# A change to a kernel

A Trainium2 kernel in Tile for eight cores. Each change is traced through the code before it is run; then its result is given, and at the end why.

## The inputs

From the reference program:

~~~python
kernel_name = 'mk_seq_preln_d1_jaxref_r8_76c04f'
_drawn_inputs = setup_float32
def setup_float32(seed: int=0):
    np.random.seed(seed)
    _w = jnp.asarray
    def _L0_attn_setup():
        import jax, jax.numpy as jnp
        import numpy as np
        D_MODEL = 128
        H = 16
        DH = D_MODEL // H
        WIN = 7
        PAD = WIN // 2
        B, L = (2, 512)
        key = jax.random.key(0)
        ks = jax.random.split(key, 12)
        s = lambda k, shape: jax.random.normal(k, shape, dtype=jnp.float32) * 0.02
        return {'x': jax.random.normal(ks[0], (B, L, D_MODEL), dtype=jnp.float32), 'wq': s(ks[1], (D_MODEL, D_MODEL)), 'wk': s(ks[2], (D_MODEL, D_MODEL)), 'wv': s(ks[3], (D_MODEL, D_MODEL)), 'wo': s(ks[4], (D_MODEL, D_MODEL)), 'bo': s(ks[5], (D_MODEL,)), 'cw1': s(ks[6], (H, 32, 1)), 'cb1': s(ks[7], (H, 32)), 'cw2': s(ks[8], (H, 32, 32)), 'cb2': s(ks[9], (H, 32)), 'cw3': s(ks[10], (H, 1, 32)), 'cb3': s(ks[11], (H, 1))}
    _L0_attn_in = _L0_attn_setup()
    def _L0_ffn_setup():
        import jax, jax.numpy as jnp
        import numpy as np
        HIDDEN = 128
        FFN = 512
        NUM_EXPERTS = 8
        TOP_K = 2
        BATCH, SEQ = (2, 256)
        key = jax.random.key(0)
        ks = jax.random.split(key, 6)
        s_h = 1.0 / np.sqrt(HIDDEN)
        s_f = 1.0 / np.sqrt(FFN)
        return {'hidden_states': jax.random.normal(ks[0], (BATCH, SEQ, HIDDEN), jnp.float32), 'gate_w': jax.random.uniform(ks[1], (HIDDEN, NUM_EXPERTS), jnp.float32, -s_h, s_h), 'gate_b': jax.random.uniform(ks[2], (NUM_EXPERTS,), jnp.float32, -s_h, s_h), 'w1': jax.random.uniform(ks[3], (NUM_EXPERTS, HIDDEN, FFN), jnp.float32, -s_h, s_h), 'w3': jax.random.uniform(ks[4], (NUM_EXPERTS, HIDDEN, FFN), jnp.float32, -s_h, s_h), 'w2': jax.random.uniform(ks[5], (NUM_EXPERTS, FFN, HIDDEN), jnp.float32, -s_f, s_f)}
    _L0_ffn_in = _L0_ffn_setup()
    _d = {'L0_attn_x': _L0_attn_in['x'], 'L0_attn_wq': _L0_attn_in['wq'], 'L0_attn_wk': _L0_attn_in['wk'], 'L0_attn_wv': _L0_attn_in['wv'], 'L0_attn_wo': _L0_attn_in['wo'], 'L0_attn_bo': _L0_attn_in['bo'], 'L0_attn_cw1': _L0_attn_in['cw1'], 'L0_attn_cb1': _L0_attn_in['cb1'], 'L0_attn_cw2': _L0_attn_in['cw2'], 'L0_attn_cb2': _L0_attn_in['cb2'], 'L0_attn_cw3': _L0_attn_in['cw3'], 'L0_attn_cb3': _L0_attn_in['cb3'], 'L0_ffn_gate_w': _L0_ffn_in['gate_w'], 'L0_ffn_gate_b': _L0_ffn_in['gate_b'], 'L0_ffn_w1': _L0_ffn_in['w1'], 'L0_ffn_w3': _L0_ffn_in['w3'], 'L0_ffn_w2': _L0_ffn_in['w2']}
    _x0 = _d['L0_attn_x']
    _d['L0_attn_x'] = jax.random.normal(jax.random.fold_in(jax.random.key(0), 1), (4, 1024, 128), dtype=_x0.dtype)
    del _x0
    return _d
def setup_float32(seed=0):
    import zlib
    import numpy as np
    out = dict(_drawn_inputs(seed))
    spreads = {}
    factors = {'L0_attn_wq': 8.0,
     'L0_attn_wk': 8.0,
     'L0_attn_wv': 2.694,
     'L0_attn_cw1': 64.0,
     'L0_attn_cb1': 64.0,
     'L0_attn_cw2': 64.0,
     'L0_attn_cb2': 64.0,
     'L0_attn_cw3': 64.0,
     'L0_ffn_gate_b': 3.245,
     'L0_attn_cb3': 8.0}
    for name, (base, spread) in spreads.items():
        noise = np.random.default_rng([zlib.crc32(name.encode()), seed]).standard_normal(out[name].shape)
        drawn = base * np.exp(spread * noise) if base else spread * noise
        out[name] = jnp.asarray(drawn.astype(out[name].dtype))
    for name, factor in factors.items():
        out[name] = (out[name] * factor).astype(out[name].dtype)
    return out
def setup_inputs():
    return {k: jnp.asarray(v).astype(jnp.bfloat16) for k, v in setup_float32(0).items()}
~~~

## The kernel

This version passes the check below.

~~~python
from concourse import mybir
import concourse.bass as bass
from concourse.ap import AP
from concourse.libnrt import CoreAddress, get_dma_mask_from_physical, logical_to_physical_core_id
F32 = mybir.dt.float32
BF = mybir.dt.bfloat16
U32 = mybir.dt.uint32
ALU = mybir.AluOpType
ACTF = mybir.ActivationFunctionType
AX = mybir.AxisListType
ET = mybir.EngineType
P = 128
D = 128
H = 16
W = 7
T = 512
NE = 8
FF = 512
EPS = 1e-5
def input_shard_spec():
    return {"L0_attn_x": (("core_a", "core_b"), None, None)}
def win(tile_ap, start, n):
    base = tile_ap[:, start:start + n]
    return AP(base.tensor, base.offset, [list(base.ap[0]), [1, W], [1, n]])
def bc(ap, axis, n):
    a = ap.unsqueeze(axis)
    s = list(a.shape)
    s[axis] = n
    return a.to_broadcast(s)
def kernel(tc, ins, outs):
    nc = tc.nc
    out = outs[0]
    I = {k.replace("L0_attn_", "").replace("L0_ffn_", "f_"): v[(slice(None),) * len(v.shape)] for k, v in ins.items()}
    x = I["x"]
    V, S, G, PE, SP = nc.vector, nc.scalar, nc.gpsimd, nc.tensor, nc.sync
    from contextlib import ExitStack
    with ExitStack() as es:
        cst = es.enter_context(tc.sbuf_pool(name="cst", bufs=1))
        wk = es.enter_context(tc.sbuf_pool(name="wk", bufs=2))
        hp = es.enter_context(tc.sbuf_pool(name="hp", bufs=4))
        ps = es.enter_context(tc.tile_pool(name="ps", bufs=1, space=bass.MemoryType.PSUM))
        def sb(shape, dt, name):
            return cst.tile(shape, dt, name=name)
        def bank(b, shape, dt=F32):
            return ps.tile(shape, dt, name="bank%d" % b, tag="bank%d" % b)
        xs = [sb([P, 2, 2, D], BF, "xs%d" % c) for c in range(2)]
        xr = x[0].rearrange("(h c p j) d -> c p h (j d)", h=2, p=P, c=2)
        xh = sb([6, D], BF, "xh")
        wn = sb([P, 4, D], BF, "wn")
        cw2s = sb([P, 4, 32], BF, "cw2s")
        cw1s = sb([P, 4], BF, "cw1s")
        cb1s = sb([P, 4], BF, "cb1s")
        cb2s = sb([P, 4], BF, "cb2s")
        cw3s = sb([P, 4], BF, "cw3s")
        cb3s = sb([1, H], BF, "cb3s")
        bob = sb([1, D], BF, "bob")
        gws = sb([P, NE], BF, "gws")
        gbs = sb([1, NE], BF, "gbs")
        w1s = sb([P, NE, FF], BF, "w1s")
        w3s = sb([P, NE, FF], BF, "w3s")
        w2s = sb([P, NE, 4, D], BF, "w2s")
        for c in range(2):
            SP.dma_start(out=xs[c][:].rearrange("p h j d -> p h (j d)"), in_=xr[c])
        for i, k in enumerate(("wq", "wk")):
            SP.dma_start(out=wn[:, i], in_=I[k][:, :])
        SP.dma_start(out=xh[:], in_=x[0, 509:515, :])
        with nc.allow_non_contiguous_dma(reason="tiny"):
            SP.dma_start(out=cw1s[:], in_=I["cw1"].rearrange("(t h) j o -> (h j) (t o)", h=4))
            SP.dma_start(out=cb1s[:], in_=I["cb1"].rearrange("(t h) j -> (h j) t", h=4))
            SP.dma_start(out=cw2s[:], in_=I["cw2"].rearrange("(t h) j i -> (h j) t i", h=4))
        SP.dma_start(out=wn[:, 2], in_=I["wv"][:, :])
        with nc.allow_non_contiguous_dma(reason="tiny"):
            SP.dma_start(out=cb2s[:], in_=I["cb2"].rearrange("(t h) j -> (h j) t", h=4))
            SP.dma_start(out=cw3s[:], in_=I["cw3"].rearrange("(t h) o i -> (h i) (t o)", h=4))
        SP.dma_start(out=cb3s[:], in_=I["cb3"].rearrange("h o -> o h"))
        SP.dma_start(out=wn[:, 3], in_=I["wo"][:, :])
        SP.dma_start(out=bob[:], in_=I["bo"].unsqueeze(0))
        SP.dma_start(out=gws[:], in_=I["f_gate_w"][:, :])
        SP.dma_start(out=gbs[:], in_=I["f_gate_b"].unsqueeze(0))
        for e0, e1 in ((0, 2), (2, 4), (4, 6), (6, 8)):
            SP.dma_start(out=w1s[:, e0:e1], in_=I["f_w1"][e0:e1].rearrange("e d f -> d e f"))
            SP.dma_start(out=w3s[:, e0:e1], in_=I["f_w3"][e0:e1].rearrange("e d f -> d e f"))
            SP.dma_start(out=w2s[:, e0:e1].rearrange("p e c d -> p e (c d)"),
                         in_=I["f_w2"][e0:e1].rearrange("e (p c) d -> p e (c d)", c=4))
        def stats(dst, src, rows=P):
            st = wk.tile([P, 6], F32, name="lnst", bufs=4)
            V.bn_stats(st[:rows], src)
            V.bn_aggr(dst, st[:rows])
        def rstd(mv, n):
            rs = wk.tile([P, n], F32, name="lnrs%d" % n)
            G.tensor_scalar(rs[:], mv[:, :, 1], EPS, 1.0, ALU.add, ALU.mult)
            G.tensor_tensor(rs[:], rs[:], mhalf[:, 0:n], ALU.pow)
            return rs
        B = {}
        def lnapply(dst, src, mv, rs):
            return V.tensor_scalar(dst, src, mv, rs, ALU.subtract, ALU.mult)
        g1 = sb([P, 4, W], F32, "g1")
        h1c = sb([P, 4, W], BF, "h1c")
        g2 = sb([P, 4, W], F32, "g2")
        h2c = sb([P, 4, W], F32, "h2c")
        warm = sb([P, 1], F32, "warm")
        cw3m = sb([P, 4, 4], BF, "cw3m")
        gm = sb([P, W, 4, 4], BF, "gm")
        cmx = sb([P, H], F32, "cmx")
        cz = sb([P, W, H], F32, "cz")
        csum = sb([P, H], F32, "csum")
        conn2 = sb([P, 2, W, H], BF, "conn2")
        wT = sb([P, 4, D], BF, "wT")
        xnT = sb([P, T + 6], BF, "xnT")
        qT = sb([P, T], BF, "qT")
        kT = sb([P, T + 6], BF, "kT")
        vT = sb([P, T + 6], BF, "vT")
        xnh = sb([6, D], BF, "xnh")
        xn1 = [sb([P, 2, D], BF, "xn1%d" % c) for c in range(2)]
        utri = sb([P, P], BF, "utri")
        io8 = sb([P, NE], F32, "io8")
        iop = sb([P, 1], F32, "iop")
        io1 = sb([P, P, 4], BF, "io1")
        every = sb([P, 8, 2, 2, D], BF, "every")
        cc = es.enter_context(tc.collective(replica_groups=[list(range(8))], shared_outs=[every[:]], sems=2))
        of = out.rearrange("b s d -> (b s) d").rearrange("(r c p j) d -> c p r (j d)", p=P, r=8, c=2)
        def p_xn1(c):
            for j in range(2):
                lnapply(xn1[c][:, j], xs[c][:, bass.ds(B["halfv"], 1), j], mv1[:, 2 * c + j, 0:1], B["rs1", c][:, j:j + 1])
        def p_pt(c, b):
            B["p", c] = bank(b, [P, 2, P], BF)
            for j in range(2):
                PE.transpose(B["p", c][:, j], xn1[c][:, j], idb[:])
        def p_xnT(c, eng):
            eng(xnT[:, 3 + c * 256:3 + (c + 1) * 256].rearrange("d (p j) -> d j p", j=2), B["p", c][:])
        def p_mm(i, c, b):
            o, n = (3 + c * 256, 256) if i == 0 else (c * 259, 259)
            B["m", i, c] = bank(b, [P, n])
            PE.matmul(B["m", i, c][:], lhsT=wT[:, i], rhs=xnT[:, o:o + n], start=True, stop=True)
        def p_ev(i, c, eng):
            o, n = (c * 256, 256) if i == 0 else (c * 259, 259)
            eng((qT, kT, vT)[i][:, o:o + n], B["m", i, c][:])
        def pair(shape, dt, name):
            return [sb(shape, dt, "%s%d" % (name, c)) for c in range(2)]
        prod, ee, u2, fw = pair([P, W, 256], BF, "prod"), pair([P, 2, W, H], BF, "ee"), pair([P, 2, 2, W * H], BF, "u2"), pair([P, 2, W, H], BF, "fw")
        mx, z, den = pair([P, 2, H], F32, "mx"), pair([P, 2, W, H], F32, "z"), pair([P, 2, H], F32, "den")
        fwT, prod2 = pair([W * H, 256], BF, "fwT"), pair([P, W, 256], BF, "prod2")
        x2, xn2, xn2T, mv2 = pair([P, 2, D], F32, "x2"), pair([P, 2, D], BF, "xn2"), pair([P, 256], BF, "xn2T"), pair([P, 2, 2], F32, "mv2")
        m8, i8, oh, sel = pair([P, 2, 8], F32, "m8"), pair([P, 2, 8], U32, "i8"), pair([P, 2, 2, NE], BF, "oh"), pair([P, 2, NE], BF, "sel")
        posm, Gt, wsl = pair([P, 2, NE], BF, "posm"), pair([P, 2, 2, P, 4], BF, "Gt"), pair([P, NE], F32, "wsl")
        dr = [es.enter_context(tc.tile_pool(name="dr%d" % c, bufs=1, space=bass.MemoryType.DRAM)).tile([P, 2 * NE], BF, name="dr%d" % c) for c in range(2)]
        owt = pair([P, 2, 2, NE], F32, "owt")
        dl, th, ww, cw = pair([P, 2], F32, "dl"), pair([P, 2], F32, "th"), pair([P, 2, 2], F32, "ww"), pair([P, 2, NE], BF, "cw")
        xg, ysb, CT, mines = pair([P, NE, P], BF, "xg"), pair([P, NE, P], BF, "ysb"), pair([P, P, 2, NE], BF, "CT"), pair([P, 2, D], BF, "mine")
        def warm_pe(n, b, N=4):
            w_ = bank(b, [P, 4, P])
            for _ in range(n):
                PE.matmul(w_[:, 0:N], lhsT=ones[:], rhs=bc(ones[:], 1, N), start=True, stop=True)
        def s_prod(c, h, eng=V):
            t = c * 256 + h[0]
            n = h[1] - h[0]
            eng.tensor_tensor(prod[c][:, :, h[0]:h[1]], bc(qT[:, t:t + n], 1, W), win(kT, t, n), ALU.mult)
        def s_sc(c, j, b):
            if j == 0:
                B["sc", c] = bank(b, [P, 2, W, H])
            for w in range(W):
                PE.matmul(B["sc", c][:, j, w], lhsT=prod[c][:, w, j * P:(j + 1) * P], rhs=hB[:], start=True, stop=True)
        def s_mx(c):
            V.tensor_reduce(mx[c][:], B["sc", c][:].rearrange("p j w h -> p j h w"), AX.X, ALU.max)
        def s_z(c):
            V.tensor_tensor(z[c][:], B["sc", c][:], bc(mx[c][:], 2, W), ALU.subtract)
        def s_ee(c):
            S.activation(ee[c][:], z[c][:], ACTF.Exp, scale=float(8.0 ** -0.5))
        def s_u2(c):
            V.tensor_tensor(u2[c][:], bc(ee[c][:].rearrange("p j w h -> p j (w h)"), 1, 2), bc(conn2[:].rearrange("p k w h -> p k (w h)"), 2, 2), ALU.mult)
        def s_den(c):
            V.tensor_reduce(den[c][:], u2[c][:, 1].rearrange("p j (w h) -> p j h w", w=W), AX.X, ALU.add)
        def s_rec(c):
            V.reciprocal(den[c][:], den[c][:])
        def s_fw(c):
            V.tensor_tensor(fw[c][:], u2[c][:, 0].rearrange("p j (w h) -> p j w h", w=W), bc(den[c][:], 2, W), ALU.mult)
        def s_pft(c, b):
            B["pft", c] = bank(b, [W * H, 2, P], BF)
            for j in range(2):
                PE.transpose(B["pft", c][:, j], fw[c][:, j].rearrange("p w h -> p (w h)"), idb[:])
        def s_fwT(c):
            S.copy(fwT[c][:], B["pft", c][:].rearrange("q j p -> q (j p)"))
        def s_pa(c, b):
            B["pa", c] = bank(b, [P, 2, D])
            for j in range(2):
                PE.matmul(B["pa", c][:, j], lhsT=idb[:], rhs=xs[c][:, bass.ds(B["halfp"], 1), j], start=(j == 0), stop=False, skip_group_check=True)
                PE.matmul(B["pa", c][:, j], lhsT=ones[0:1, :], rhs=bob[:], start=False, stop=False, skip_group_check=True)
        def s_pf(c, g, b):
            B["pf", c, g] = bank(b, [P, 2, 256])
            for w in range(2 * g, min(2 * g + 2, W)):
                PE.matmul(B["pf", c, g][:, w - 2 * g], lhsT=esel[:, w], rhs=fwT[c][:], start=True, stop=True)
        def s_fx(c, g):
            n = min(2, W - 2 * g)
            fx = hp.tile([P, 2, 256], BF, name="fx")
            S.copy(fx[:, 0:n], B["pf", c, g][:, 0:n])
            B["pf", c, g] = fx
        def s_p2(c, g, eng=V):
            n = min(2, W - 2 * g)
            eng.tensor_tensor(prod2[c][:, 2 * g:2 * g + n], B["pf", c, g][:, 0:n], win(vT, c * 256, 256)[:, 2 * g:2 * g + n], ALU.mult)
        def s_proj(c, g, last=False):
            ws = range(2 * g, min(2 * g + 2, W))
            for w in ws:
                for j in range(2):
                    PE.matmul(B["pa", c][:, j], lhsT=prod2[c][:, w].rearrange("d (p j) -> d j p", j=2)[:, j], rhs=wT[:, 3], start=False, stop=(last and w == ws[-1]), skip_group_check=True)
        def s_stats(c):
            sts = [wk.tile([P, 6], F32, name="lnst", bufs=4) for _ in range(2)]
            for j in range(2):
                V.bn_stats(sts[j][:], B["pa", c][:, j])
            for j in range(2):
                V.bn_aggr(mv2[c][:, j], sts[j][:])
        def s_rstd(c):
            B["rs", c] = rstd(mv2[c], 2)
        def s_apply(c):
            for j in range(2):
                lnapply(xn2[c][:, j], B["pa", c][:, j], mv2[c][:, j, 0:1], B["rs", c][:, j:j + 1])
        def s_x2(c):
            S.copy(x2[c][:], B["pa", c][:])
        def s_pt(c, b):
            B["pt", c] = bank(b, [P, 2, P], BF)
            for j in range(2):
                PE.transpose(B["pt", c][:, j], xn2[c][:, j], idb[:])
        def s_xn2T(c):
            S.copy(xn2T[c][:], B["pt", c][:].rearrange("d j p -> d (j p)"))
        def s_pgb(c, b):
            B["pg", c] = bank(b, [P, 2, NE])
            PE.matmul(B["pg", c][:], lhsT=ones[0:1, :], rhs=bc(gbs[:], 1, 2), start=True, stop=False, skip_group_check=True)
        def s_pg(c):
            for j in range(2):
                PE.matmul(B["pg", c][:, j], lhsT=xn2T[c][:, j * P:(j + 1) * P], rhs=gws[:], start=False, stop=True, skip_group_check=True)
        def s_top(c):
            for j in range(2):
                V.max(m8[c][:, j], B["pg", c][:, j])
            for j in range(2):
                V.max_index(i8[c][:, j], m8[c][:, j], B["pg", c][:, j])
        def s_oh(c):
            V.tensor_tensor(oh[c][:], bc(bc(io8[:], 1, 2), 1, 2), bc(i8[c][:, :, 0:2].rearrange("p j k -> p k j"), 3, NE), ALU.is_equal)
        def s_sel(c):
            V.tensor_tensor(sel[c][:], oh[c][:, 0], oh[c][:, 1], ALU.add)
        def s_pp(c, b):
            pp = B["pp", c] = bank(b, [P, 2, NE])
            for l, j, i in ((utri, 0, 0), (ones, 1, 0), (utri, 1, 1)):
                for k in range(2):
                    PE.matmul(pp[:, j], lhsT=l[:], rhs=oh[c][:, k, i], start=(i == 0 and k == 0), stop=(i == j and k == 1))
        def s_posm(c):
            V.tensor_tensor(posm[c][:], B["pp", c][:], sel[c][:], ALU.mult)
        def s_G(c, q):
            V.tensor_tensor(Gt[c][:, q], bc(io1[:], 1, 2), bc(posm[c][:, :, 4 * q:4 * q + 4], 2, P), ALU.is_equal)
        def s_dl(c):
            G.tensor_tensor(dl[c][:], m8[c][:, :, 0], m8[c][:, :, 1], ALU.subtract)
        def s_th(c):
            S.activation(th[c][:], dl[c][:], ACTF.Tanh, scale=0.5)
        def s_cw(c):
            G.tensor_scalar(ww[c][:, 0], th[c][:], 0.5, 0.5, ALU.mult, ALU.add)
            G.tensor_scalar(ww[c][:, 1], th[c][:], -0.5, 0.5, ALU.mult, ALU.add)
            G.tensor_tensor(owt[c][:], oh[c][:], bc(ww[c][:], 3, NE), ALU.mult)
            G.tensor_tensor(cw[c][:], owt[c][:, 0], owt[c][:, 1], ALU.add)
        def s_bc(c):
            SP.dma_start(out=dr[c][:], in_=posm[c][:].rearrange("p j e -> p (j e)"))
            SP.dma_start(out=CT[c][:].rearrange("s p j e -> s (p j e)"), in_=dr[c][:].rearrange("p x -> (p x)").unsqueeze(0).to_broadcast([P, P * 2 * NE]))
        def s_eq(c):
            V.tensor_scalar(CT[c][:], CT[c][:], iop[:, 0:1], None, ALU.is_equal)
        def s_wsl(c, b):
            B["wsl", c] = bank(b, [P, NE])
            for e in range(NE):
                for j in range(2):
                    PE.matmul(B["wsl", c][:, e:e + 1], lhsT=Gt[c][:, e // 4, j, :, e % 4], rhs=cw[c][:, j, e:e + 1], start=(j == 0), stop=(j == 1))
        def s_wcp(c):
            V.tensor_copy(wsl[c][:], B["wsl", c][:])
        def s_px(c, q, b):
            B["px", c, q] = bank(b, [P, P, 4])
            for j in range(2):
                PE.matmul(B["px", c, q][:], lhsT=xn2[c][:, j], rhs=Gt[c][:, q, j], start=(j == 0), stop=(j == 1))
        def s_G2(c, q, h):
            V.tensor_tensor(Gt[c][:, q, :, :, 2 * h:2 * h + 2], bc(io1[:, :, 0:2], 1, 2), bc(posm[c][:, :, 4 * q + 2 * h:4 * q + 2 * h + 2], 2, P), ALU.is_equal)
        def s_px2(c, q, h, b):
            B["px", c, q, h] = bank(b, [P, P, 2])
            for j in range(2):
                PE.matmul(B["px", c, q, h][:], lhsT=xn2[c][:, j], rhs=Gt[c][:, q, j, :, 2 * h:2 * h + 2], start=(j == 0), stop=(j == 1))
        def s_xg2(c, q, h):
            S.copy(xg[c][:, 4 * q + 2 * h:4 * q + 2 * h + 2], B["px", c, q, h][:].rearrange("d s e -> d e s"))
        def s_xg(c, q):
            S.copy(xg[c][:, 4 * q:4 * q + 4], B["px", c, q][:].rearrange("d s e -> d e s"))
        def m_p1(k):
            c, e = k // NE, k % NE
            p1 = B["p1", k] = bank(k % 2, [P, 4, P])
            for f in range(4):
                PE.matmul(p1[:, f], lhsT=w1s[:, e].rearrange("d (p c) -> d c p", c=4)[:, f], rhs=xg[c][:, e], start=True, stop=True)
        def m_p3(k):
            c, e = k // NE, k % NE
            p3 = B["p3", k] = bank(2 + k % 2, [P, 4, P])
            for f in range(4):
                PE.matmul(p3[:, f], lhsT=w3s[:, e].rearrange("d (p c) -> d c p", c=4)[:, f], rhs=xg[c][:, e], start=True, stop=True)
        def m_s1(k, parts=1):
            B["s1", k] = hp.tile([P, 4, P], BF, name="s1")
            n = 4 // parts
            for f in range(0, 4, n):
                S.activation(B["s1", k][:, f:f + n], B["p1", k][:, f:f + n], ACTF.Silu)
        def m_hh(k, parts=1):
            B["hh", k] = hp.tile([P, 4, P], BF, name="hh")
            n = 4 // parts
            for f in range(0, 4, n):
                V.tensor_tensor(B["hh", k][:, f:f + n], B["s1", k][:, f:f + n], B["p3", k][:, f:f + n], ALU.mult)
        def m_down(k, b):
            c, e = k // NE, k % NE
            if e % 4 == 0 or k >= 14:
                B["ys", k // 4] = bank(b, [P, 4, P])
            for f in range(4):
                PE.matmul(B["ys", k // 4][:, e % 4], lhsT=B["hh", k][:, f], rhs=w2s[:, e, f], start=(f == 0), stop=(f == 3))
        def s_ysb(c, e0, e1):
            for e in range(e0, e1):
                S.activation(ysb[c][:, e], B["ys", 2 * c + e0 // 4][:, e % 4], ACTF.Copy, scale=wsl[c][:, e:e + 1])
        def s_ysg(c, e0, e1):
            S.copy(ysb[c][:, e0:e1], B["ys", 2 * c + e0 // 4][:, e0 % 4:(e1 - 1) % 4 + 1])
            G.tensor_tensor(ysb[c][:, e0:e1], ysb[c][:, e0:e1], bc(wsl[c][:, e0:e1], 2, P), ALU.mult)
        def s_yp(c, b):
            B["yp", c] = bank(b, [P, 2, D])
        def s_scat(c, e0, e1):
            for e in range(e0, e1):
                for j in range(2):
                    PE.matmul(B["yp", c][:, j], lhsT=CT[c][:, :, j, e], rhs=ysb[c][:, e], start=(e == 0 and j == 0), stop=(e == NE - 1), skip_group_check=True)
        def s_mine(c):
            V.tensor_tensor(mines[c][:], B["yp", c][:], x2[c][:], ALU.add)
        ordered = dict(engines={ET.PE, ET.Activation, ET.DVE, ET.Pool})
        def send(c):
            mine = mines[c]
            for arm in tc.SwitchCoreId([ET.Pool, ET.SP], n=128):
                r = arm.logical % 8
                base = arm.logical - r
                dst = logical_to_physical_core_id(base, 0)
                if r == 0:
                    if c == 0:
                        cc.wait_entry_barrier(synchronizes=[every[:]])
                    G.tensor_copy(every[:, 0, c], mine[:])
                    tot = sum(bin(get_dma_mask_from_physical(logical_to_physical_core_id(base + q, 0), dst)).count("1") for q in range(1, 8))
                    cc.wait_inc(cc.sems[c], tot, acquire=[every[:, :, c]])
                    SP.dma_start(out=of[c], in_=every[:, :, c].rearrange("p r j d -> p r (j d)"))
                else:
                    me = logical_to_physical_core_id(arm.logical, 0)
                    pa_ = CoreAddress.from_physical(dst)
                    cc.remote_dma(every[:, r, c], mine[:], remote_sem=cc.sems[c], pid=pa_.pnc, routing_id=pa_.rid,
                                  dma_engine_mask=get_dma_mask_from_physical(me, dst))
        A_, V_ = S.copy, V.tensor_copy
        with tc.manual_schedule(**ordered):
            ones = sb([P, P], BF, "ones")
            V.memset(ones[:], 1.0)
            esel = sb([W * H, W, P], BF, "esel")
            V.memset(esel[:].rearrange("q w d -> q (w d)"), 1.0)
            halfv = B["halfv"] = V.partition_id() % 2
            hmask = sb([6, 2], F32, "hmask")
            V.memset(hmask[:], 1.0)
            G.affine_select(out=hmask[:, 0:1], in_=hmask[:, 0:1], pattern=[[0, 1]], compare_op=ALU.is_ge, fill=0.0, base=-3, channel_multiplier=1)
            G.affine_select(out=hmask[:, 1:2], in_=hmask[:, 1:2], pattern=[[0, 1]], compare_op=ALU.is_ge, fill=0.0, base=2, channel_multiplier=-1)
            idb = sb([P, P], BF, "idb")
            G.affine_select(out=idb[:], in_=ones[:], pattern=[[-1, P]], compare_op=ALU.is_equal, fill=0.0, base=0, channel_multiplier=1)
            posi = sb([P, P], mybir.dt.int32, "posi")
            G.iota(posi[:], pattern=[[1, P]], base=0, channel_multiplier=0)
            hB = sb([P, H], BF, "hB")
            m4 = sb([P, 4], BF, "m4")
            G.affine_select(out=hB[:], in_=ones[:, 0:H], pattern=[[-8, H]], compare_op=ALU.is_ge, fill=0.0, base=0, channel_multiplier=1)
            G.affine_select(out=hB[:], in_=hB[:], pattern=[[8, H]], compare_op=ALU.is_ge, fill=0.0, base=7, channel_multiplier=-1)
            G.affine_select(out=m4[:], in_=ones[:, 0:4], pattern=[[-32, 4]], compare_op=ALU.is_ge, fill=0.0, base=0, channel_multiplier=1)
            G.affine_select(out=m4[:], in_=m4[:], pattern=[[32, 4]], compare_op=ALU.is_ge, fill=0.0, base=31, channel_multiplier=-1)
            tl = sb([P, 1], F32, "tl")
            S.activation(tl[:], ones[:, 0:1], ACTF.Gelu)
            mhalf = sb([P, 5], F32, "mhalf")
            V.memset(mhalf[:], -0.5)
            pos = sb([P, W], F32, "pos")
            hI = sb([6, 6], BF, "hI")
            bd = sb([P, 4, P], BF, "bd")
            V.memset(bd[:].rearrange("p a b -> p (a b)"), 0.0)
            mv1 = sb([P, 5, 2], F32, "mv1")
            V.memset(mv1[:], 1.0)
            V.tensor_scalar(pos[:], posi[:, 0:W], 1.0 / 6.0, None, ALU.mult)
            V.tensor_scalar(hI[:], idb[0:6, 0:6], hmask[:, bass.ds(halfv, 1)], None, ALU.mult)
            warm_pe(9, 4)
            B["halfp"] = PE.partition_id() % 2
            st1 = [wk.tile([P, 6], F32, name="st1", bufs=5) for _ in range(5)]
            for j in range(2):
                V.bn_stats(st1[j][:], xs[0][:, bass.ds(halfv, 1), j])
            for j in range(2):
                V.bn_aggr(mv1[:, j], st1[j][:])
            B["rs1", 0] = rstd(mv1[:, 0:2], 2)
            for j in range(2):
                V.bn_stats(st1[2 + j][:], xs[1][:, bass.ds(halfv, 1), j])
            V.bn_stats(st1[4][0:6], xh[:])
            for j in range(2):
                V.bn_aggr(mv1[:, 2 + j], st1[2 + j][:])
            V.bn_aggr(mv1[0:6, 4], st1[4][0:6])
            B["rs1", 1] = rstd(mv1[:, 2:5], 3)
            G.tensor_tensor(cw3m[:], bc(cw3s[:], 2, 4), bc(m4[:], 1, 4), ALU.mult)
            G.affine_select(out=esel[:].rearrange("q w (h d) -> q w h d", d=8), in_=esel[:].rearrange("q w (h d) -> q w h d", d=8),
                            pattern=[[-16, W], [-1, H], [0, 8]], compare_op=ALU.is_equal, fill=0.0, base=0, channel_multiplier=1)
            pw = bank(5, [P, 3, D], BF)
            for i in range(2):
                PE.transpose(pw[:, i], wn[:, i], idb[:])
            p_xn1(0)
            V.tensor_tensor(g1[:], bc(cw1s[:], 2, W), bc(pos[:], 1, 4), ALU.mult)
            V.tensor_tensor(g1[:], g1[:], bc(cb1s[:], 2, W), ALU.add)
            A_(wT[:, 0:2], pw[:, 0:2])
            S.activation(h1c[:], g1[:], ACTF.Gelu)
            p_pt(0, 2)
            p_xnT(0, A_)
            for h in range(0, 1):
                r = slice(32 * h, 32 * h + 32)
                V.transpose(out=bd[r, :, r], in_=cw2s[r, :, :])
            lnapply(xnh[:], xh[:], mv1[0:6, 4, 0:1], B["rs1", 1][0:6, 2:3])
            pth = bank(0, [P, 6])
            PE.matmul(pth[:], lhsT=xnh[:], rhs=hI[:], start=True, stop=True)
            p_xn1(1)
            for h in range(1, 4):
                r = slice(32 * h, 32 * h + 32)
                V.transpose(out=bd[r, :, r], in_=cw2s[r, :, :])
            A_(xnT[:, 0:3], pth[:, 0:3])
            A_(xnT[:, T + 3:T + 6], pth[:, 3:6])
            p_mm(0, 0, 6)
            p_mm(1, 0, 7)
            p_pt(1, 3)
            warm_pe(1, 4, 2)
            p_ev(0, 0, A_)
            p_xnT(1, A_)
            p_ev(1, 0, V_)
            pc2 = bank(0, [P, 4, W])
            for t in range(4):
                PE.matmul(pc2[:, t], lhsT=bd[:, t], rhs=h1c[:, t], start=True, stop=True)
            V.tensor_tensor(g2[:], pc2[:], bc(cb2s[:], 2, W), ALU.add)
            S.activation(h2c[:], g2[:], ACTF.Gelu)
            p_mm(1, 1, 2)
            p_ev(1, 1, A_)
            p_mm(0, 1, 1)
            warm_pe(2, 4, 2)
            s_prod(0, (0, 128))
            p_ev(0, 1, A_)
            S.activation(warm[:], h2c[:, 0, 0:1], ACTF.Exp)
            pwo = bank(0, [P, 2, D], BF)
            for i in range(2):
                PE.transpose(pwo[:, i], wn[:, 2 + i], idb[:])
            warm_pe(2, 7, 2)
            V.tensor_tensor(gm[:], bc(h2c[:].rearrange("p t w -> p w t"), 3, 4), bc(cw3m[:], 1, W), ALU.mult)
            s_sc(0, 0, 4)
            pc3 = bank(5, [P, W, H])
            PE.matmul(pc3[:], lhsT=ones[:], rhs=gm[:].rearrange("p w t h -> p (w t h)"), start=True, stop=False)
            PE.matmul(pc3[:], lhsT=ones[0:1, :], rhs=bc(cb3s[:], 1, W), start=False, stop=True)
            s_prod(0, (128, 256))
            warm_pe(1, 3, 2)
            s_sc(0, 1, 4)
            warm_pe(4, 3)
            V.tensor_reduce(cmx[:], pc3[:].rearrange("p w h -> p h w"), AX.X, ALU.max)
            V.tensor_tensor(cz[:], pc3[:], bc(cmx[:], 1, W), ALU.subtract)
            s_mx(0)
            S.activation(conn2[:, 0], cz[:], ACTF.Exp)
            A_(wT[:, 2:4], pwo[:])
            s_prod(1, (0, 128), G)
            s_prod(1, (128, 256), G)
            p_mm(2, 0, 3)
            p_mm(2, 1, 6)
            s_pa(0, 7)
            warm_pe(4, 5)
            s_sc(1, 0, 6)
            s_sc(1, 1, 6)
            s_z(0)
            s_ee(0)
            p_ev(2, 0, A_)
            p_ev(2, 1, A_)
            V.tensor_reduce(csum[:], conn2[:, 0].rearrange("p w h -> p h w"), AX.X, ALU.add)
            V.scalar_tensor_tensor(conn2[:, 1], bc(csum[:], 1, W), 1e-9, conn2[:, 0], ALU.mult, ALU.add)
            G.affine_select(out=utri[:], in_=ones[:], pattern=[[1, P]], compare_op=ALU.is_ge, fill=0.0, base=0, channel_multiplier=-1)
            G.tensor_copy(io8[:], posi[:, 0:NE])
            G.iota(iop[:], pattern=[[0, 1]], base=1, channel_multiplier=1, allow_small_or_imprecise_dtypes=True)
            G.iota(io1[:], pattern=[[1, P], [0, 4]], base=1, channel_multiplier=0, allow_small_or_imprecise_dtypes=True)
            s_u2(0)
            s_den(0)
            s_rec(0)
            s_fw(0)
            s_pft(0, 5)
            warm_pe(2, 0, 2)
            s_fwT(0)
            s_mx(1)
            s_z(1)
            s_ee(1)
            for g, b in enumerate((0, 2, 1, 3)):
                s_pf(0, g, b)
            s_fx(0, 1)
            s_p2(0, 0)
            s_p2(0, 3)
            s_fx(0, 2)
            s_p2(0, 1)
            s_proj(0, 0)
            s_proj(0, 3, False)
            s_p2(0, 2)
            s_u2(1)
            s_proj(0, 1)
            s_proj(0, 2, True)
            S.activation(warm[:], ee[1][:, 0, 0, 0:1], ACTF.Silu)
            s_den(1)
            s_rec(1)
            s_pa(1, 6)
            warm_pe(5, 3, 2)
            s_stats(0)
            s_rstd(0)
            s_fw(1)
            s_pft(1, 4)
            s_fwT(1)
            s_pgb(0, 0)
            warm_pe(4, 3, 2)
            s_apply(0)
            s_pt(0, 5)
            s_xn2T(0)
            s_pf(1, 0, 2)
            s_fx(1, 0)
            s_pg(0)
            s_pf(1, 1, 3)
            s_p2(1, 0, G)
            s_fx(1, 1)
            s_p2(1, 1, G)
            s_top(0)
            s_oh(0)
            s_pf(1, 2, 2)
            warm_pe(2, 4, 2)
            s_pf(1, 3, 3)
            s_pp(0, 1)
            s_sel(0)
            s_fx(1, 2)
            s_fx(1, 3)
            s_x2(0)
            s_dl(0)
            warm_pe(3, 0, 2)
            s_posm(0)
            s_bc(0)
            s_G2(0, 0, 0)
            s_px2(0, 0, 0, 4)
            s_xg2(0, 0, 0)
            s_G2(0, 0, 1)
            s_px2(0, 0, 1, 5)
            s_xg2(0, 0, 1)
            s_G(0, 1)
            s_proj(1, 0)
            s_px(0, 1, 7)
            s_p2(1, 2)
            s_p2(1, 3)
            s_proj(1, 1)
            m_p1(0)
            s_proj(1, 2, False)
            s_proj(1, 3, True)
            m_p3(0)
            m_s1(0)
            s_stats(1)
            s_rstd(1)
            m_hh(0)
            for k in range(1, 14):
                m_p1(k)
                if k == 5:
                    s_wsl(0, 6)
                if k == 7:
                    s_px(1, 0, 7)
                if k == 8:
                    s_wsl(1, 7)
                if k == 9:
                    s_px(1, 1, 6)
                if k == 10:
                    s_yp(0, 7)
                    s_scat(0, 0, 4)
                if k == 12:
                    s_scat(0, 4, 8)
                m_p3(k)
                if k == 4:
                    s_xn2T(1)
                    s_pg(1)
                if k == 5:
                    s_pp(1, 7)
                if k >= 2:
                    m_down(k - 2, (4, 5, 4, 5)[(k - 2) // 4])
                if k == 2:
                    s_apply(1)
                if k == 3:
                    s_pgb(1, 5)
                    s_pt(1, 7)
                if k == 4:
                    s_top(1)
                    s_oh(1)
                    s_dl(1)
                if k == 5:
                    s_sel(1)
                    s_posm(1)
                    s_bc(1)
                    s_G(1, 0)
                if k == 6:
                    s_wcp(0)
                if k == 7:
                    s_xg(1, 0)
                    s_G(1, 1)
                if k == 8:
                    s_wcp(1)
                if k == 9:
                    s_eq(0)
                if k == 11:
                    s_xg(1, 1)
                    s_eq(1)
                if k == 13:
                    s_mine(0)
                m_s1(k)
                m_hh(k)
                if k == 1:
                    s_xg(0, 1)
                    s_x2(1)
                    s_th(0)
                    s_cw(0)
                if k == 5:
                    s_th(1)
                    s_cw(1)
                if k == 6:
                    s_ysg(0, 0, 4)
                if k == 10:
                    s_ysg(0, 4, 8)
        send(0)
        with tc.manual_schedule(**ordered):
            for k in range(14, 16):
                m_p1(k)
                m_p3(k)
                m_down(k - 2, 5)
                if k == 14:
                    s_ysg(1, 0, 4)
                m_s1(k, 1 if k < 15 else 2)
                m_hh(k, 1 if k < 15 else 2)
            s_yp(1, 6)
            s_scat(1, 0, 4)
            s_ysb(1, 4, 6)
            m_down(14, 4)
            s_ysb(1, 6, 7)
            m_down(15, 1)
            s_ysb(1, 7, 8)
            s_scat(1, 4, 7)
            s_scat(1, 7, 8)
            s_mine(1)
        send(1)
~~~

## The check

Each version is built for the chip and then run in the instruction-level simulator with its race detector on. The run must end, and the outputs must be finite and agree with the reference within bounds. A version can fail by a data race, a semaphore race, a deadlock, NaN or inf, wrong values, a read of memory that it has not written, or a refusal by the build. The simulator fills memory that was never written with NaN and refuses most reads of bytes that still belong to an earlier tile. Tile gives a tile its slot at its first write; tiles of one tag take their slots in the order in which the code first writes them, while other ready work may be reordered; a deadlock over slots is found when the kernel is built. The race detector takes semaphore waits and drains, with what follows from them, as order. Queue order serves between TensorE's matmuls and transposes, except in the row-tile case below; on another engine it does not order a compute instruction's write after an earlier compute instruction's read, whatever the distance. It also counts as data races, when nothing orders them, two engines on one PSUM bank and 32-partition quadrant, reads included; two matmuls from different row tiles of one tiling mode into one bank and quadrant; and two Pool instructions in which different Q7 cores both read or both write the same 16 partitions, the cores being counted from each operand's start partition. A wait on an engine's compute instruction covers its earlier compute instructions. Most reads of SBUF or PSUM bytes last written under another tensor's name are refused, padding included.

## Change 1, to the kernel above

~~~diff
--- before.py
+++ after.py
@@ -320,6 +320,50 @@
                     PE.matmul(B["yp", c][:, j], lhsT=CT[c][:, :, j, e], rhs=ysb[c][:, e], start=(e == 0 and j == 0), stop=(e == NE - 1), skip_group_check=True)
         def s_mine(c):
             V.tensor_tensor(mines[c][:], B["yp", c][:], x2[c][:], ALU.add)
+        most = sb([P, 2], F32, "most")
+        flag = sb([P, 1], mybir.dt.int32, "flag")
+        def s_most(c):
+            V.tensor_reduce(most[96:P, c:c + 1], B["pp", c][96:P, 1], AX.X, ALU.max)
+        def s_flag():
+            V.tensor_tensor(flag[96:P], most[96:P, 0:1], most[96:P, 1:2], ALU.max)
+        def overflow(c):
+            pos2, xg2, wsl2 = sb([P, 2, NE], BF, "pos2%d" % c), sb([P, NE, P], BF, "xg2%d" % c), sb([P, NE], F32, "wsl2%d" % c)
+            CT2, ysb2 = sb([P, 2, NE, P], BF, "CT2%d" % c), sb([P, NE, P], BF, "ysb2%d" % c)
+            V.tensor_scalar(pos2[:], posm[c][:], float(P), None, ALU.subtract)
+            for q in range(2):
+                V.tensor_tensor(Gt[c][:, q], bc(io1[:], 1, 2), bc(pos2[:, :, 4 * q:4 * q + 4], 2, P), ALU.is_equal)
+                px = bank(5, [P, P, 4])
+                for j in range(2):
+                    PE.matmul(px[:], lhsT=xn2[c][:, j], rhs=Gt[c][:, q, j], start=(j == 0), stop=(j == 1))
+                S.copy(xg2[:, 4 * q:4 * q + 4], px[:].rearrange("d s e -> d e s"))
+                pct = bank(6, [P, 2, 4, P], BF)
+                for e in range(4):
+                    for j in range(2):
+                        PE.transpose(pct[:, j, e], Gt[c][:, q, j, :, e], idb[:])
+                for j in range(2):
+                    S.copy(CT2[:, j, 4 * q:4 * q + 4], pct[:, j])
+            pw_ = bank(5, [P, NE])
+            for e in range(NE):
+                for j in range(2):
+                    PE.matmul(pw_[:, e:e + 1], lhsT=Gt[c][:, e // 4, j, :, e % 4], rhs=cw[c][:, j, e:e + 1], start=(j == 0), stop=(j == 1))
+            V.tensor_copy(wsl2[:], pw_[:])
+            for e in range(NE):
+                p1, p3 = bank(0, [P, 4, P]), bank(2, [P, 4, P])
+                for p, w in ((p1, w1s), (p3, w3s)):
+                    for f in range(4):
+                        PE.matmul(p[:, f], lhsT=w[:, e].rearrange("d (p c) -> d c p", c=4)[:, f], rhs=xg2[:, e], start=True, stop=True)
+                s1, hh = hp.tile([P, 4, P], BF, name="s1"), hp.tile([P, 4, P], BF, name="hh")
+                S.activation(s1[:], p1[:], ACTF.Silu)
+                V.tensor_tensor(hh[:], s1[:], p3[:], ALU.mult)
+                py = bank(1, [P, P])
+                for f in range(4):
+                    PE.matmul(py[:], lhsT=hh[:, f], rhs=w2s[:, e, f], start=(f == 0), stop=(f == 3))
+                S.activation(ysb2[:, e], py[:], ACTF.Copy, scale=wsl2[:, e:e + 1])
+            yo = bank(6, [P, 2, D])
+            for e in range(NE):
+                for j in range(2):
+                    PE.matmul(yo[:, j], lhsT=CT2[:, j, e], rhs=ysb2[:, e], start=(e == 0 and j == 0), stop=(e == NE - 1), skip_group_check=True)
+            V.tensor_tensor(x2[c][:], x2[c][:], yo[:], ALU.add)
         ordered = dict(engines={ET.PE, ET.Activation, ET.DVE, ET.Pool})
         def send(c):
             mine = mines[c]
@@ -533,6 +577,7 @@
             s_px2(0, 0, 1, 5)
             s_xg2(0, 0, 1)
             s_G(0, 1)
+            s_most(0)
             s_proj(1, 0)
             s_px(0, 1, 7)
             s_p2(1, 2)
@@ -546,7 +591,7 @@
             s_stats(1)
             s_rstd(1)
             m_hh(0)
-            for k in range(1, 14):
+            for k in range(1, 16):
                 m_p1(k)
                 if k == 5:
                     s_wsl(0, 6)
@@ -584,6 +629,8 @@
                     s_bc(1)
                     s_G(1, 0)
                 if k == 6:
+                    s_most(1)
+                    s_flag()
                     s_wcp(0)
                 if k == 7:
                     s_xg(1, 0)
@@ -597,8 +644,10 @@
                     s_eq(1)
                 if k == 13:
                     s_mine(0)
-                m_s1(k)
-                m_hh(k)
+                if k == 14:
+                    s_ysg(1, 0, 4)
+                m_s1(k, 1 if k < 15 else 2)
+                m_hh(k, 1 if k < 15 else 2)
                 if k == 1:
                     s_xg(0, 1)
                     s_x2(1)
@@ -611,16 +660,13 @@
                     s_ysg(0, 0, 4)
                 if k == 10:
                     s_ysg(0, 4, 8)
+            count = nc.values_load(flag[P - 1:P, 0:1], min_val=0, max_val=2 * P, skip_runtime_bounds_check_because="a count of the 256 tokens of a chunk")
+        with tc.If(count > 128):
+            for c in range(2):
+                overflow(c)
+            s_mine(0)
         send(0)
         with tc.manual_schedule(**ordered):
-            for k in range(14, 16):
-                m_p1(k)
-                m_p3(k)
-                m_down(k - 2, 5)
-                if k == 14:
-                    s_ysg(1, 0, 4)
-                m_s1(k, 1 if k < 15 else 2)
-                m_hh(k, 1 if k < 15 else 2)
             s_yp(1, 6)
             s_scat(1, 0, 4)
             s_ysb(1, 4, 6)
~~~

### Trace

1. Hunks in order.
- New names: `most` [P,2] F32, `flag` [P,1] int32; helpers `s_most`, `s_flag`; `overflow(c)`, with its own `cst` tiles, tags `bank0`, `bank1`, `bank2`, `bank5`, `bank6`, and the `hp` tags `s1` and `hh`.
- `s_most(0)` is inserted after `s_G(0, 1)`; it reads bank 1.
- The expert loop grows from `range(1, 14)` to `range(1, 16)`.
- At k == 6, `s_most(1)` (bank 7) and `s_flag()` are added.
- At k == 14, `s_ysg(1, 0, 4)` moves in; `m_s1` and `m_hh` take the parts argument.
- A `values_load` of `flag`, then `tc.If(count > 128)` running `overflow(0)`, `overflow(1)` and `s_mine(0)`, stand before `send(0)`. The old k = 14, 15 loop leaves the second manual section.

2. What does `flag` hold? `utri` keeps column minus partition >= 0, so `pp[:, 1]` at partition 127 is all of j = 0 plus all of j = 1, the chunk's count per expert. `s_most` takes the max over eight experts on partitions 96 to 127; `s_flag` takes the larger of both chunks. Only [96:P] is written and only row 127 is loaded, so no unwritten byte is read. Both SBUF inputs of the max start at partition 96, the same quadrant, so the Vector hang condition in the Trainium skill's VectorE page does not arise.

3. Is bank 1 still `pp` 0 at `s_most(0)`? `s_pp(0, 1)` wrote it. The next tile of tag `bank1` is `m_p1(1)`, in the loop; `m_p1(0)` uses bank 0. The read precedes that first write in code, and the release covers it. For `s_most(1)`, `s_pp(1, 7)` is at k == 5 and the next bank 7 tile is `s_px(1, 0, 7)` at k == 7. Closed by the trip numbers 5, 6, 7.

4. Are trips 14 and 15 unchanged inside the loop?
- k = 2: `m_down(0, 4)`; e = 0 opens bank 4.
- k = 10: `m_down(8, 4)`; opens `B["ys", 2]` on bank 4.
- k = 14: `m_p1` bank 0, `m_p3` bank 2, `m_down(12, (4,5,4,5)[3])` = bank 5. e = 4, so `e % 4 == 0` opens `B["ys", 3]` on bank 5. Then `s_ysg(1, 0, 4)` reads `B["ys", 2]`.
- k = 15: `m_p1` bank 1, `m_p3` bank 3, `m_down(13, 5)`; e = 5 and k < 14 inside `m_down`, so it writes column 1 of the same bank 5 tile.

Banks and order match the removed loop.

5. What is live when the first section ends? `hh` 14 and `hh` 15 are read by `m_down(14, 4)` and `m_down(15, 1)` later. `B["yp", 0]` on bank 7 is read by the second `s_mine(0)`. `B["ys", 3]` on bank 5, with experts 4 and 5 of chunk 1, is read by `s_ysb(1, 4, 6)`: `B["ys", 2 * c + e0 // 4]` is 2 + 1 = 3, columns 0 and 1. That call stands in the second manual section, after the If. `m_down(14, 4)` only rebinds the name afterwards.

6. Does `overflow` take any of those slots? Its first PSUM tile is `px = bank(5, [P, P, 4])`, first written by `PE.matmul(px[:], lhsT=xn2[c][:, j], ...)` with c = 0, q = 0. Tag `bank5` belongs to pool `ps`, `bufs=1`. Its only slot is held by `B["ys", 3]`. That tile is released when all its accessors are done, and the last is `s_ysb(1, 4, 6)`.

So the matmul in the If needs the slot, the slot needs `s_ysb(1, 4, 6)`, and `s_ysb(1, 4, 6)` comes after the If and after `send(0)`. The If is scheduled as one discrete unit, so nothing from outside can be interleaved into it.

7. Could ACT run `s_ysb(1, 4, 6)` before the If? Its data are ready: `wsl[1]` from k == 8 and bank 5 from k = 14, 15. But it is traced in a later section behind the branch and behind the core switch of `send(0)`, and the printed lines give no place in the first section for it. Only a scheduler hoisting it over both control-flow blocks would break the cycle. Whether the condition would ever be true does not matter, since slots are assigned for the block when the kernel is built.

8. Remaining slots. Bank 6: `s_px(1, 1, 6)` at k == 9 is read by `s_xg(1, 1)` at k == 11, so it is free; `pct` is 2·4·128·2 = 2048 bytes, one bank. Banks 0, 1, 2 hold p1(14), p1(15), p3(14), all read by trip 15. Bank 7 is untouched by `overflow`. Tag `hh` has four slots with two held (14, 15), so two stay free for the 16 new tiles if any free slot may be taken. The k = 14, 15 tiles may tighten this, but bank 5 is met earlier.

9. Values and operands. `pos2` = posm − 128 turns 129..256 into 1..128, matching `io1`; integers to 256 are exact in bf16. `PE.transpose` of `Gt` gives slot rows by token columns, which is what the `yo` matmul's lhsT needs. `x2[c]` is added to before the second `s_mine(0)` and before `s_mine(1)`. The Trainium skill's PSUM page has `first_mm` clear has_written bits over the bank; in `yo`, only e = 0, j = 0 has start, and j = 1 overwrites cleared bits. Sound. New SBUF is about 16 KiB for the two chunks, against roughly 100 KiB in the larger tiles, so space closes.

10. Weighing. The arithmetic of the overflow path holds and the moved trips are the same. The fault is that moving trips 14 and 15 ahead of the If leaves `B["ys", 3]` occupying the single `bank5` slot across the block, while `overflow(0)` asks for `bank5` first thing. This circular wait over a slot would be found while the kernel is built, before any race or value could show. The forecast is a deadlock; a small chance remains that the scheduler lifts the reader ahead of the branch.

Verdict before the run: it deadlocks (chance of passing: 6 in 100).

### Result

The version deadlocked.

~~~text
concourse.bass_interp.DeadlockException: Deadlock detected!
Tile hh_1097 (needed by I-1029, BassTileConditionalBlock from kernel.py::664) is waiting for a slot of tag 'hh' (without tag= or offset=, a tile's tag is its name) of pool 'hp' (bufs=4); only 2 of that tag's slots are held (by hh_1018, hh_999), but this control-flow block can't start until as many are free as its body uses.
If the tiles on a line above must be live at the same time, raise bufs= for their tag or give some of them another tag.
Core 0, ins I-1499, BassTileSwitchBlock from kernel.py::370 deadlocked waiting for instruction I-1498, InstTensorTensor from kernel.py::322 to complete in instruction I-1499
Core 0, ins I-1679, InstMatmult from kernel.py::320 deadlocked waiting for instruction I-1481, InstMatmult from kernel.py::365 to start in instruction I-1679
Core 0, ins I-1680, InstMatmult from kernel.py::320 deadlocked waiting for instruction I-1481, InstMatmult from kernel.py::365 to start in instruction I-1680
Core 0, ins I-1680, InstMatmult from kernel.py::320 deadlocked waiting for instruction I-1679, InstMatmult from kernel.py::320 to start in instruction I-1680
Core 0, ins I-1681, InstMatmult from kernel.py::320 deadlocked waiting for instruction I-1680, InstMatmult from kernel.py::320 to start in instruction I-1681
Core 0, ins I-1682, InstMatmult from kernel.py::320 deadlocked waiting for instruction I-1681, InstMatmult from 
~~~

## Trying a fix

The message names tag `hh` of pool `hp`, bufs=4: `hh_1018` and `hh_999` hold two slots, and the If at line 664 cannot start until its body's count is free. The two are `hh` 14 and 15, which `m_down(14, 4)` and `m_down(15, 1)` read after the If. `overflow` writes sixteen `hh` tiles; with two slots free, its reserved count must be three or four. Step 8 wrongly let it run on two. Moving trips 14 and 15 ahead of the If set this off. The body needs a tag of its own, which keeps the bulk path and its order. Step 6's bank 5 is not in the printed part; `B["ys", 3]` needs it until `s_ysb(1, 4, 6)`. Bank 4 is free after `s_ysg(1, 0, 4)`, so `px` and `pw_` move there.

~~~diff
--- before.py
+++ after.py
@@ -333,5 +333,5 @@
             for q in range(2):
                 V.tensor_tensor(Gt[c][:, q], bc(io1[:], 1, 2), bc(pos2[:, :, 4 * q:4 * q + 4], 2, P), ALU.is_equal)
-                px = bank(5, [P, P, 4])
+                px = bank(4, [P, P, 4])
                 for j in range(2):
                     PE.matmul(px[:], lhsT=xn2[c][:, j], rhs=Gt[c][:, q, j], start=(j == 0), stop=(j == 1))
@@ -343,5 +343,5 @@
                 for j in range(2):
                     S.copy(CT2[:, j, 4 * q:4 * q + 4], pct[:, j])
-            pw_ = bank(5, [P, NE])
+            pw_ = bank(4, [P, NE])
             for e in range(NE):
                 for j in range(2):
@@ -353,5 +353,5 @@
                     for f in range(4):
                         PE.matmul(p[:, f], lhsT=w[:, e].rearrange("d (p c) -> d c p", c=4)[:, f], rhs=xg2[:, e], start=True, stop=True)
-                s1, hh = hp.tile([P, 4, P], BF, name="s1"), hp.tile([P, 4, P], BF, name="hh")
+                s1, hh = hp.tile([P, 4, P], BF, name="s1"), hp.tile([P, 4, P], BF, name="hh2")
                 S.activation(s1[:], p1[:], ACTF.Silu)
                 V.tensor_tensor(hh[:], s1[:], p3[:], ALU.mult)
~~~

All four `hh2` slots are free at the If, and the `s1` tiles of trips 14 and 15 are read before it. Banks 0, 1, 2, 4 and 6 have no reader left outside; bank 5 and bank 7 stay untouched by `overflow`. The new tag costs 4 KiB per partition, which fits. What remains is a fault that the deadlock hid: the register load of `flag`, or the second `s_mine(0)` before the send. Neither shows one in the code, so a pass is likelier. Chance of passing: 77 in 100.

The patched version passed the check.

The run confirms that the block builds once its body uses `hh2` and bank 4; the patched version was not run on a chip. No run took the `hh2` hunk or the two bank hunks alone, so the need for the bank move is not proven. The patch cures the fault and keeps the whole change; it gives up 4 KiB per partition. The message names two remedies: another tag, which the patch takes for `hh`, and a larger `bufs=`, which was not run.

The try's sentence that moving trips 14 and 15 ahead of the If set this off is wrong for `hh`. With those trips left behind `send(0)`, `hh` 12 and 13 would be alive across the If in their place, since `m_down(12, ...)` and `m_down(13, ...)` stood in the later section. What set it off is a body that takes tag `hh` at a place where two of its tiles are still to be read.

## Why change 1 failed

The rule that decides the case comes from the message: a control-flow block can't start until, for each tag from which its body allocates tiles (here `hh`), as many slots are free as those tiles use. Slots that would come free in turn inside the block do not count before it starts.

Before the change no block that used `hh` stood between the last two trips and their `m_down` calls. Trips 14 and 15 were in the manual section after `send(0)`, together with their readers. `hh` 12 and 13 were alive across `send(0)`, but its arms allocate no tile of that tag, so a held slot delayed nothing there.

For bank 5 the same rule applies to a tag with one slot: a tile written before the block and read only after it must not share a tag with the body, unless its reader is scheduled ahead of the block. No run showed that second cycle by itself.

On a chip. The build stops while the instructions are being ordered, so no program exists and nothing reaches a chip.

The trace in hindsight. The forecast of a deadlock was right. It rested on another tile than the one reported: steps 6 and 10 decided it on `bank5`, while the message names `hh`. Step 5 had the needed fact, that `hh` 14 and 15 are read later. Step 10 calls the move of trips 14 and 15 the fault; that can explain only the bank 5 cycle, not the reported wait for `hh`.

Step 8's "bank 5 is met earlier" decides nothing: the block waits for its slots before it starts, and the reported wait is for `hh`. Its "two stay free for the 16 new tiles if any free slot may be taken" rests on a guess that two free slots let the block start, which the message refutes.

The bank 5 cycle is unconfirmed; the patched version does not have it, since `px` and `pw_` use bank 4. The result does not settle step 7's doubt, which is about `s_ysb(1, 4, 6)` on ACT; for `hh` it shows that no hoisting of the later `m_down` readers freed the slots.

To carry over. When a conditional block is placed between the writing and the reading of pool tiles, list for every tag the block's body uses the tiles still alive across it, and compare free slots with what the body uses, not with one.
